# A change to a kernel

A Trainium2 kernel in Tile. Each change is traced through the code before it is run; then its result is given, and at the end why.

## The inputs

From the reference program:

~~~python
kernel_name = 'mk_cond_resid_d1_seqx_r2_c37050'
_drawn_inputs = setup_inputs
def setup_inputs(seed: int=0):
    np.random.seed(seed)
    _w = jnp.asarray
    def _rec_inputs():
        import jax
        import jax.numpy as jnp
        _rk = jax.random.key(seed)
        x = 7.22e-05 + 1 * jax.random.normal(jax.random.fold_in(_rk, 1), (8, 512, 1024), jnp.float32)
        _lenS = 512 - jax.random.randint(jax.random.fold_in(_rk, 7), (8,), 0, max(1, 512 // 4) + 1, jnp.int32)
        _lenS2 = 512 - jax.random.randint(jax.random.fold_in(_rk, 8), (8,), 0, max(1, 512 // 4) + 1, jnp.int32)
        cond_2048 = jax.random.bernoulli(jax.random.fold_in(_rk, 11), 0.5063, (8, 1024)).astype(jnp.float32)
        return (x, cond_2048)
    x, cond_2048 = _rec_inputs()
    def _L0_cond_setup():
        import jax, jax.numpy as jnp
        import numpy as np
        NH = 8
        NEG = -1e+30
        key = jax.random.key(seed)
        k1, k2, k3, k4 = jax.random.split(key, 4)
        B, D, T = (4, 512, 1024)
        x = jax.random.normal(k1, (B, D, T), dtype=jnp.float32)
        mask = jax.random.randint(k2, (B, T), 0, 2).astype(jnp.float32)
        lim = float(np.sqrt(6.0 / (D + D)))
        Wq = jax.random.uniform(k3, (D, D), dtype=jnp.float32, minval=-lim, maxval=lim)
        Wo = jax.random.uniform(k4, (D, D), dtype=jnp.float32, minval=-lim, maxval=lim)
        return {'x': x, 'mask': mask, 'Wq': Wq, 'Wo': Wo}
    _L0_cond_all = _L0_cond_setup()
    _L0_cond_in = {k: v for k, v in _L0_cond_all.items() if k in ('Wq', 'Wo')}
    del _L0_cond_all
    return {'x': x, 'cond_2048': cond_2048, 'L0_cond_Wq': _L0_cond_in['Wq'], 'L0_cond_Wo': _L0_cond_in['Wo']}
def setup_inputs(seed=0):
    import zlib
    import numpy as np
    out = dict(_drawn_inputs(seed))
    spreads = {}
    factors = {}
    for name, (base, spread) in spreads.items():
        noise = np.random.default_rng([zlib.crc32(name.encode()), seed]).standard_normal(out[name].shape)
        drawn = base * np.exp(spread * noise) if base else spread * noise
        out[name] = jnp.asarray(drawn.astype(out[name].dtype))
    for name, factor in factors.items():
        out[name] = (out[name] * factor).astype(out[name].dtype)
    return out
~~~

## The kernel

This version passes the check below. Parts that the changes do not touch are left out, as marked.

~~~python
import math
from collections import defaultdict, deque
from contextlib import ExitStack
import concourse.bass as bass
import concourse.tile as tile
from concourse import mybir
from concourse.masks import make_identity
from concourse._compat import with_exitstack
F32 = mybir.dt.float32
I32 = mybir.dt.int32
AF = mybir.ActivationFunctionType
ALU = mybir.AluOpType
AX = mybir.AxisListType
PSUM = bass.MemoryType.PSUM
DRAM = bass.MemoryType.DRAM
# ... lines 16 to 18 left out
Q = 32
SHORT = 544
LONG = 576
TINY = 1e-26
@with_exitstack
def attention_of_all_tokens(ctx, tc, x, mask, out, ident, wqT, woT):
    nc = tc.nc
    B, D, T = x.shape
    P = 128
    DK = D // NH
    SCALE = 1.0 / math.sqrt(DK)
    ND = D // P
    NT = T // P
    NB = 512
    NN = T // NB
    G = NB // P
    A = P // Q
    sb = ctx.enter_context(tc.tile_pool(name="gsb", bufs=2))
    ps = ctx.enter_context(tc.tile_pool(name="gps", bufs=2, space=PSUM))
    dr = ctx.enter_context(tc.tile_pool(name="gdr", bufs=2, space=DRAM))
    def bank(name):
        return ps.tile([P, NB], F32, tag="t", name=name, bufs=4)
    xs, cqs, ncs, npens = {}, {}, {}, {}
    def load_batch(b):
        xs[b] = []
# ... lines 44 to 64 left out
        nm = f"{b}_{pr}"
# ... lines 66 to 98 left out
    def spread(b, pr, h):
        if (b, pr) not in vds:
            return
        v4 = sb.tile([P, DK, T // Q], F32, tag="v4", name=f"v4_{b}_{pr}_{h}", bufs=2)
        for a in range(A):
            nc.sync.dma_start(
                v4[a * Q : (a + 1) * Q, :, :].rearrange("i (d j) b -> i d (j b)", d=2),
                vds[b, pr][h * DK : (h + 1) * DK, :].rearrange("(d i) n -> i d n", i=Q),
            )
        v4s[b, pr, h] = v4
    es, rs, sums, ris, tes, rbs, cTs, avs = {}, {}, {}, {}, {}, {}, {}, {}
    def scores(u):
        b, pr, h, c = u
        nm = "%d_%d_%d_%d" % u
# ... lines 113 to 136 left out
        b, pr, h, c = u
# ... lines 138 to 140 left out
    def invert(head):
        ris[head] = sb.tile([P, NT], F32, tag="ri", name="ri_%d_%d_%d" % head)
        nc.vector.reciprocal(ris[head], sums.pop(head))
    def shares(head):
        b, pr, h = head
        nm = "%d_%d_%d" % head
        ri = ris.pop(head)
        pt = bank(f"pr_{nm}")
# ... lines 149 to 151 left out
        row = dr.tile([NT, P], F32, tag="row", name=f"row_{nm}")
        nc.sync.dma_start(row, rt)
        if h == 0:
            rbs[b, pr] = sb.tile([P, T], F32, tag="rb", name=f"rb_{nm}", bufs=1)
# ... lines 156 to 159 left out
    def attend(head, part):
        b, pr, h = head
        nm = "%d_%d_%d" % head
# ... lines 163 to 165 left out
        av = avs[head]
# ... lines 167 to 179 left out
        rows = slice(h * DK, (h + 1) * DK)
# ... lines 181 to 186 left out
                sb.tile([P, NB], F32, tag="cT", name=f"cT_{nm}_{n}", bufs=10) for n in range(NN)
# ... lines 188 to 197 left out
        for n in range(NN):
            cols = slice(n * NB, (n + 1) * NB)
# ... lines 200 to 207 left out
    def output(b, ec, n):
        nm = f"{b}_{ec}_{n}"
        cols = slice(n * NB, (n + 1) * NB)
        xr = sb.tile([P, NB], F32, tag="xr", name=f"xr_{nm}")
        nc.sync.dma_start(xr, x[b, ec * P : (ec + 1) * P, cols])
        po = bank(f"po_{nm}")
# ... lines 214 to 228 left out
    with tc.manual_schedule():
# ... lines 230 to 235 left out
        last = None
        for i in range(len(heads) + 1):
            head = heads[i] if i < len(heads) else None
            before = heads[i - 1] if i else None
            if head:
# ... lines 241 to 245 left out
                elif pr == ND - 2 and b + 1 < B:
                    load_batch(b + 1)
                    load_mask(b + 1)
            for s in range(NT // 2):
                for c in (2 * s, 2 * s + 1):
                    if head:
                        scores((*head, c))
                    if last:
                        turn(last)
                        if last[3] == NT - 1:
                            invert(last[:3])
                    last = (*head, c) if head else None
                if s in (1, 2) and before:
                    attend(before, s - 1)
                    if s == 2 and order.index(before[:2]) + 1 < len(order):
                        spread(*order[order.index(before[:2]) + 1], before[2])
# ... lines 262 to 266 left out
                if s == 0 and before:
                    shares(before)
        while outs:
            outs.popleft()()
def attention_of_kept_tokens(ctx, tc, x, mask, wq, wo, out, ident, wqT, woT, verdict, flag):
    nc = tc.nc
    B, D, T = x.shape
    P = 128
    DK = D // NH
    SCALE = 1.0 / math.sqrt(DK)
    ND = D // P
    NT = T // P
    NB = 512
    NN = T // NB
    G = NB // P
    A = P // Q
    NQ = 4
    NC = -(-LONG // P)
    LAST = NC - 1
    LP = LAST * P
    W = NC * P
    assert LP < SHORT < LONG == LP + DK and DK == P // 2
    NK = KH = END = 0
    sizes, places = [], []
    heads = [slice(h * DK, (h + 1) * DK) for h in range(2)]
    def fit_to(n):
        nonlocal NK, KH, END
        NK, KH, END = n, n // 2, n - LP
        assert DK % END == 0
        sizes[:] = [P] * LAST + [END]
        places[:] = [slice(END + c * P, END + (c + 1) * P) for c in range(LAST)] + [slice(0, END)]
    sb = ctx.enter_context(tc.tile_pool(name="fsb", bufs=2))
    ps = ctx.enter_context(tc.tile_pool(name="fps", bufs=2, space=PSUM))
    dr = ctx.enter_context(tc.tile_pool(name="fdr", bufs=2, space=DRAM))
    keep = ctx.enter_context(tc.tile_pool(name="keep", bufs=1))
    quadrant = keep.tile([P, A], F32, name="quadrant")
    within = keep.tile([P, Q], F32, name="within")
    key = keep.tile([P, NC], F32, name="key")
    kept = keep.tile([P, B], F32, name="kept")
    origin = keep.tile([P, B, NT], I32, name="origin")
    placed = keep.tile([P, B, NT], F32, name="placed")
    block_origin = keep.tile([P, NT], I32, name="block_origin")
# ... lines 309 to 315 stand in the diff
    homes = [keep.tile([B * NT, P], F32, name=f"home_{i}") for i in range(2)]
    seen = {}
    ranks = dr.tile([B * NT, P], F32, name="ranks", bufs=1)
    rows_of_x = [dr.tile([T + 1, D], F32, name=f"xd_{b}", bufs=1) for b in range(B)]
    def bank(name, tag="t"):
        return ps.tile([P, NB], F32, tag=tag, name=name, bufs=2)
    weights = {}
    xs, xbars, xmeans, xins, xcs, searches = {}, {}, {}, {}, {}, {}
    stores = [[], []]
    def load_piece(b, r, d, queue=None):
        if r == 0 and d == 0:
            xs[b] = []
        if d == 0:
            xs[b].append(sb.tile([P, ND, NB], F32, tag="x", name=f"x_{b}_{r}", bufs=NN))
        rows = x[b, d * P : (d + 1) * P, r * NB : (r + 1) * NB]
        (queue or nc.sync).dma_start(xs[b][r][:, d, :], rows)
    def turn_first(i):
        n = T // NQ
        if i == 0:
            seen["xt"] = sb.tile([P, D // Q, T // A], F32, tag="whole", name="xt_0", bufs=2)
        xt = seen["xt"].rearrange("p k n -> p (k n)").rearrange("p (k c) -> p k c", c=P)
        xt = xt[:, i * n // Q : (i + 1) * n // Q, :]
        r, at = divmod(i * n, NB)
        nc.vector.transpose(
            xt.rearrange("p k (d f) -> p k d f", d=ND),
            xs[0][r][:, :, at : at + n].rearrange("p d (k t) -> p k d t", t=Q),
        )
        for a in range(A):
            rows = rows_of_x[0][:T, a * P : (a + 1) * P]
            to = rows.rearrange("(a k t) c -> a t k c", a=A, t=Q)[i]
            (nc.sync, nc.gpsimd)[a % 2].dma_start(to, xt[a * Q : (a + 1) * Q, :, :])
    def turn(b, i):
        n = T // NQ
        r, at = divmod(i * n, NB)
        xt = sb.tile([P, n // Q, P], F32, tag="xt", name=f"xt_{b}_{i}", bufs=2)
        nc.vector.transpose(
            xt.rearrange("p k (d f) -> p k d f", d=ND),
            xs[b][r][:, :, at : at + n].rearrange("p d (k t) -> p k d t", t=Q),
        )
        def store():
            for a in range(A):
                rows = rows_of_x[b][:T, a * P : (a + 1) * P]
                if b < B - 1:
                    to = rows.rearrange("(k a t) c -> a t k c", a=A, t=Q)[i]
                else:
                    to = rows.rearrange("(a k t) c -> a t k c", a=A, t=Q)[i]
                nc.sync.dma_start(to, xt[a * Q : (a + 1) * Q, :, :])
        stores[1].append(store)
    def end_rows(b, queue=None):
        (queue or nc.gpsimd).dma_start(rows_of_x[b][T : T + 1, :], seen["zero"])
    def add_features(b, i):
        r, d = divmod(i, ND)
        if i == 0:
            xbars[b] = (sb if b else keep).tile([P, ND, NN], F32, tag=f"xbar_{min(b, 1)}", name=f"xbar_{b}")
        junk = sb.tile([P, NB], F32, tag="junka", name=f"junka_{b}_{i}", bufs=1)
        nc.scalar.activation(junk, xs[b][r][:, d, :], AF.Copy, accum_out=xbars[b][:, d, r : r + 1])
    def mean_of(b):
        total = sb.tile([P, ND], F32, tag="total", name=f"total_{b}")
        nc.vector.tensor_tensor(total, xbars[b][:, :, 0], xbars[b][:, :, 1], ALU.add)
        xmeans[b] = sb.tile([P, ND, A], F32, tag="mean", name=f"mean_{b}")
        nc.vector.tensor_tensor(
            xmeans[b],
            total.unsqueeze(2).to_broadcast([P, ND, A]),
            quadrant.unsqueeze(1).to_broadcast([P, ND, A]),
            ALU.mult,
        )
    def place_ranks(b):
        rank = sb.tile([P, T], F32, tag="rank", name=f"rank_{b}", bufs=1)
# ... lines 384 to 395 left out
    def search(b, i):
        rank, found, source = searches[b]
        junk = sb.tile([P, T], F32, tag="junk", name=f"junk_{b}_{i}", bufs=1)
# ... lines 399 to 404 left out
    def gather(b, i):
# ... lines 406 to 408 left out
        xin = sb.tile([P, D], F32, tag="xin", name=f"xin_{b}_{i}", bufs=NC)
        nc.gpsimd.indirect_dma_start(
            out=xin[:n, :],
            out_offset=None,
            in_=rows_of_x[b],
            in_offset=bass.IndirectOffsetOnAxis(ap=searches[b][2][:n, i : i + 1], axis=0),
        )
        xins[b].append(xin)
    def collect(b, i, tag="t", copy=None):
        n = sizes[i]
        xin = xins[b][i]
        pt = bank(f"xc_{b}_{i}", tag)
# ... lines 421 to 429 left out
        xcs[b] = sb.tile([P, ND, NK + 1], F32, tag="xc", name=f"xc_{b}", bufs=2)
# ... lines 431 to 436 left out
    qTs, qms, vs, tops, biases, shares = {}, {}, {}, {}, {}, {}
    pqs = {}
    def place_queries(pair):
        b, pr = pair
# ... lines 441 to 443 left out
        b, pr = pair
        place_queries(pair)
        for hf in range(2):
# ... lines 447 to 456 left out
    def project(pair, cross):
        b, pr = pair
        if not cross:
            place_queries(pair)
        for d in range(ND):
            for r in range(2):
                rows = slice(r * DK, (r + 1) * DK)
                hf = r ^ cross
                n = KH + hf
                for h in range(2):
                    at = pr * P + h * DK
# ... lines 468 to 478 left out
    def take_queries(pair):
        b, pr = pair
# ... lines 481 to 488 left out
        qms[pair] = sb.tile([P, 1], F32, tag="qm", name=f"qm_{b}_{pr}", bufs=4)
        nc.vector.tensor_copy(qms[pair], hi[:, KH : KH + 1])
    def turn_values(pair):
        nm = "%d_%d" % pair
        qT = qTs[pair]
        v = vs[pair] = sb.tile([P, NC, P], F32, tag="v", name=f"v_{nm}", bufs=2)
        pts = [bank(f"v_{nm}_{h}") for h in range(2)]
        for c in range(NC):
            for r in range(2):
                to = slice(r * DK, (r + 1) * DK)
                at = c * P + r * DK
# ... lines 500 to 517 left out
    def top_of(pair, sq):
        nm = "%d_%d" % pair
        lengths = sb.tile([P, 2 * NC], F32, tag="len", name=f"len_{nm}")
        nc.vector.tensor_reduce(
            lengths,
            sq.rearrange("p c (h d) -> p (c h) d", h=2),
            axis=AX.X,
# ... lines 525 to 528 left out
    def bias_of(pair):
        b, pr = pair
        nm = f"{b}_{pr}"
        pt = bank(f"top_{nm}")
# ... lines 533 to 539 left out
        b, pr = pair
        nm = f"{b}_{pr}"
# ... lines 542 to 545 left out
        shares[pair] = share
    es, rbs, cTs, avs, begun = {}, {}, {}, {}, set()
    reader, gate = [None, None], [None]
    behind = mybir.DependencyInfo(mybir.DependencyClass.Sync, mybir.DependencyReason.DATA)
    def note(read):
        reader[0] = reader[0] or read.ins.name
# ... lines 552 to 554 left out
    def pass_gate(mm):
        if gate[0]:
            tc.add_manual_dep(mm.ins, gate[0], behind, reason="other row tiles' banks")
            gate[0] = None
    def scores(pair, c):
        qT, nm = qTs[pair], "%d_%d_%d" % (*pair, c)
        acc = sums[pair[1] % 2]
        if c < LAST:
            e = sb.tile([P, 2, 2, KH], F32, tag="e", name=f"e_{nm}", bufs=4)
            s = [ps.tile([P, 2, NB], F32, tag="s", name=f"s_{nm}_{h}") for h in range(2)]
            for hf in range(2):
                for h in range(2):
                    for r in range(2):
                        to = slice(r * DK, (r + 1) * DK)
                        at = c * P + r * DK
                        nc.tensor.matmul(
                            s[h][to, hf, :KH],
                            qT[heads[h], at : at + DK],
                            qT[heads[h], hf * KH : (hf + 1) * KH],
# ... lines 574 to 576 left out
            of = [t[:, :, :KH] for t in s]
        else:
            e = sb.tile([P, 2, KH], F32, tag="el", name=f"el_{nm}")
            s = ps.tile([P, 2, NB], F32, tag="s", name=f"s_{nm}")
            for h in range(2):
                for hf in range(2):
                    to = slice(hf * DK, (hf + 1) * DK)
                    nc.tensor.matmul(
                        s[to, h, :KH],
                        qT[heads[h], LP : LP + DK],
                        qT[heads[h], hf * KH : (hf + 1) * KH],
# ... lines 588 to 590 left out
            of = [s[:, h, :KH] for h in range(2)]
        for h in range(2):
            act = nc.scalar.activation(
# ... lines 594 to 598 left out
                accum_out=acc[:, h, c : c + 1],
# ... lines 600 to 603 left out
    def weigh(pair, c, cross):
        v, e = vs[pair], es[pair, c]
        first = (pair, c) not in begun
        begun.add((pair, c))
        if c == 0 and first:
            avs[pair] = [bank("av_%d_%d_%d" % (*pair, hf), "av") for hf in range(2)]
        for r in range(2):
            rows = slice(r * DK, (r + 1) * DK)
            hf = r ^ cross
            for h in range(2):
                mm = nc.tensor.matmul(
                    avs[pair][hf][heads[h], :KH],
                    v[rows, c, heads[h]],
                    e[rows, h, hf, :] if c < LAST else e[rows, h, :],
                    start=(c == 0 and first),
                    stop=(c == LAST),
                )
                pass_gate(mm)
    def weigh_behind(pair, before, c):
        cross = c in (2, 4)
        if c == 0:
            if before:
                weigh(before, LAST - 1, cross)
                weigh(before, LAST, cross)
            return
        if c > 1:
            weigh(pair, c - 2, cross)
        weigh(pair, c - 1, cross)
# ... lines 632 to 669 stand in the diff
        nc.vector.tensor_copy(inv[:, :, LAST], acc[:, :, LAST])
        return inv
    def invert(pair):
        b, pr = pair
        inverses(pair)
        ri = ris[pr % 2]
        rt = sb.tile([P, Q], F32, tag="rt", name=f"rt_{b}_{pr}")
        nc.vector.transpose(rt, ri)
        row = dr.tile([2, NC, A, Q], F32, tag="row", name=f"row_{b}_{pr}")
        for a in range(A):
            nc.sync.dma_start(
                row[:, :, a, :].rearrange("h c j -> (h c) j"), rt[a * Q : a * Q + 2 * NC, :]
            )
        rb = sb.tile([P, W], F32, tag="rb", name=f"rb_{b}_{pr}")
        for h in range(2):
            nc.sync.dma_start(
                rb[h * DK : (h + 1) * DK, :],
# ... lines 687 to 692 stand in the diff
        nc.vector.tensor_tensor(end, end, rb[:, LP + DK : W], ALU.add)
        nc.vector.tensor_tensor(lowest, lowest, end, ALU.min)
        nc.vector.tensor_scalar(end, end, TINY, None, ALU.max)
        nc.vector.reciprocal(end, end)
    def contexts(pair):
        sum_last(pair)
        cT, rb = cTs[pair], rbs.pop(pair)
        nc.vector.tensor_tensor(cT, cT, rb[:, :NK], ALU.mult)
        nc.vector.tensor_copy(cT[:, NK - 1 : NK], qms.pop(pair))
    ods, gs, wholes, pos = {}, {}, {}, {}
    def place_outputs(b):
        if b not in ods:
            ods[b] = dr.tile([NK, D], F32, tag="od", name=f"od_{b}")
        return ods[b]
    def output(b, i, k, of=2):
        n = sizes[i]
        parts = P // n
        w = D // parts
        if k == 0:
            pos[b, i] = sb.tile([P, D], F32, tag="oc", name=f"oc_{b}_{i}", bufs=NC)
        oc = pos[b, i]
        cols = slice(k * w // of, (k + 1) * w // of)
        po = bank(f"po_{b}_{i}_{k}")
        for pr in range(ND):
            for j in range(parts):
                nc.tensor.matmul(
                    po[j * n : (j + 1) * n, cols],
                    cTs[b, pr][:, i * P : i * P + n],
                    woT[:, pr, j * w + cols.start : j * w + cols.stop],
                    start=(pr == 0),
                    stop=(pr == ND - 1),
                )
        note(nc.scalar.copy(oc[:, cols], po[:, cols]))
        if k + 1 < of:
            return
# ... lines 728 to 766 stand in the diff
                nc.vector.tensor_copy(
                    block_origin[a * Q : (a + 1) * Q, j::A],
                    placed[j * Q : (j + 1) * Q, 0, a * (NT // A) : (a + 1) * (NT // A)],
                )
    def in_blocks(t):
        return t.rearrange("(k f) (a n) -> a f k n", f=Q, a=A)
    def load_rows(b, i):
        g = sb.tile([P, D], F32, tag="g", name=f"g_{b}_{i}", bufs=NT)
        if b:
            nc.sync.dma_start(g, rows_of_x[b][i * P : (i + 1) * P, :])
        else:
            rows = rows_of_x[b][:T, :].rearrange("(a n) c -> a n c", a=A)
            for a in range(A):
                nc.sync.dma_start(g[a * Q : (a + 1) * Q, :], rows[a, i * Q : (i + 1) * Q, :])
        gs[b, i] = g
    def finish_blocks(b, i):
        if i == 0:
            wholes[b] = sb.tile([P, D // Q, T // A], F32, tag="whole", name=f"whole_{b}", bufs=2)
        whole = wholes[b]
        nc.vector.transpose(
            whole.rearrange("p (d a) n -> p a d n", a=A)[:, :, :, i * Q : (i + 1) * Q],
            gs.pop((b, i)).rearrange("p (a d f) -> p a d f", a=A, d=ND),
        )
        n = NT if b + 3 < B else G
        if (i + 1) % n == 0:
            cols = slice((i + 1 - n) * Q, (i + 1) * Q)
            def store(a):
                nc.sync.dma_start(
# ... lines 795 to 812 stand in the diff
            out_offset=None,
            in_=ods[b],
            in_offset=bass.IndirectOffsetOnAxis(
# ... lines 816 to 832 stand in the diff
            store()
        stores[1] = stores[0][:n]
        stores[0] = stores[0][n:]
    pairs = [(b, pr) for b in range(B) for pr in range(ND)]
    def load_weights(w, nm, queue=None):
        ws = []
        for e in range(ND):
            t = sb.tile([P, D], F32, tag="g", name=f"{nm}_{e}", bufs=NT)
            (queue or nc.sync).dma_start(t, w[e * P : (e + 1) * P, :])
            ws.append(t)
        return ws
    def turn_keys(d, tag="t"):
        pt = bank(f"wq_t{d}", tag)
        for e in range(ND):
            for k in range(ND):
                at = k * P + d * Q
                nc.tensor.matmul(
                    pt[k * Q : (k + 1) * Q, e * P : (e + 1) * P],
                    weights["wq"][e][:, at : at + Q],
                    ident,
# ... lines 853 to 855 left out
        nc.scalar.copy(wqT[:, d, :], pt)
    def turn_outputs(d):
        pt = bank(f"wo_t{d}")
        for e in range(ND):
            nc.tensor.transpose(
                pt[:, e * P : (e + 1) * P], weights["wo"][e][:, d * P : (d + 1) * P], ident
            )
        nc.scalar.copy(
            woT[:, d, :].rearrange("p (a d f) -> p a d f", a=A, d=ND),
            pt.rearrange("p (d a f) -> p a d f", a=A, d=ND),
        )
    def early():
        BC = B * NT
        mrow = keep.tile([BC, P], F32, name="mrow")
        nc.sync.dma_start(mrow, mask.rearrange("b (c p) -> (b c) p", p=P))
        for r in range(NN):
# ... lines 872 to 874 left out
        seen["zero"] = keep.tile([1, D], F32, name="zero")
        nc.gpsimd.memset(seen["zero"], 0.0)
        end_rows(0, nc.scalar)
        make_identity(nc, ident)
        ones = keep.tile([P, P], F32, name="ones")
        nc.gpsimd.memset(ones, 1.0)
        upto = keep.tile([P, P], F32, name="upto")
        before = keep.tile([BC, B, NT], F32, name="before")
        same = keep.tile([BC, B], F32, name="same")
        def where(t, src, pattern, op, base, mult):
            nc.gpsimd.affine_select(
                t, src, pattern=pattern, compare_op=op, fill=0.0, base=base, channel_multiplier=mult
# ... lines 887 to 890 left out
        nc.gpsimd.tensor_copy(before, same.unsqueeze(2).to_broadcast([BC, B, NT]))
        where(before, before, [[NT, B], [1, NT]], ALU.is_gt, 0, -1)
        nc.gpsimd.iota(
            key, pattern=[[P, NC]], base=0, channel_multiplier=1, allow_small_or_imprecise_dtypes=True
        )
        for ri in ris:
            nc.gpsimd.memset(ri, 1.0)
        nc.vector.tensor_reduce(
            quadrant, ident.rearrange("p (a f) -> p a f", a=A), axis=AX.X, op=ALU.add
# ... lines 900 to 904 left out
        spread = keep.tile([BC, 2, P], F32, name="spread")
# ... lines 906 to 911 left out
        pt = bank("mcol_t")
# ... lines 913 to 915 left out
        pr = bank("rank_t")
# ... lines 917 to 923 left out
        rank = keep.tile([BC, P], F32, name="rank_row")
# ... lines 925 to 929 left out
        for r in range(NN):
            pt = bank(f"rank_{r}")
# ... lines 932 to 952 left out
        for i in range(NC):
            search(0, i)
        for i in range(ND):
            turn_keys(i, ("av", "t")[i % 2])
        for b in range(B):
            nc.vector.tensor_scalar(pads[:, b, :], key, kept[:, b : b + 1], None, ALU.is_ge)
        nc.vector.tensor_scalar(pens, pads, NEG, None, ALU.mult)
        seen.update(totals=totals, spread=spread, mcol=mcol, upto=upto, before=before)
    def load_mixed():
        BC = B * NT
        mids = slice(NT, (B - 1) * NT)
        by_rows = mask.rearrange("b (c p) -> b c p", p=P)
        by_blocks = mask[1 : B - 1].rearrange("b (a c q) -> a b c q", a=A, q=Q)
        mixed = seen["mixed"] = keep.tile([BC, P], F32, tag="mixed", name="mixed")
# ... lines 967 to 970 left out
    def rank_mixed():
        BC = B * NT
        mixed, totals, spread, mcol = (seen[k] for k in ("mixed", "totals", "spread", "mcol"))
        pt = bank("mixed_t")
        nc.tensor.transpose(pt[:, :BC], mixed, ident[:BC, :BC])
        nc.scalar.copy(mcol, pt[:, :BC])
        nc.vector.tensor_reduce(totals[:, 0:1], mixed, axis=AX.X, op=ALU.add)
        nc.vector.tensor_copy(spread[:, 0, :], totals[:, 0:1].to_broadcast([BC, P]))
        pr = bank("rank_mixed_t")
        nc.tensor.matmul(pr[:BC, :P], mcol, seen["upto"], start=True, stop=False)
        nc.tensor.matmul(
            pr[:BC, :P],
            seen["before"].rearrange("p b c -> p (b c)"),
            spread[:, 0, :],
# ... lines 985 to 987 left out
        rank = seen["rank"] = keep.tile([BC, P], F32, tag="mixed_rank", name="mixed_rank")
        note(nc.scalar.copy(rank, pr[:BC, :P]))
        nc.sync.dma_start(ranks, rank)
    def count_blanks():
        for c in range(LAST):
            nc.vector.tensor_scalar(blanks[:, :, c], kept, -1.0, float(NK), ALU.mult, ALU.add)
        nc.vector.tensor_scalar(
            blanks[:DK, :, LAST], kept[:DK, :], -1.0, float(KH), ALU.mult, ALU.add
        )
        nc.vector.tensor_scalar(blanks[:DK, :, LAST], blanks[:DK, :, LAST], 0.0, None, ALU.max)
        nc.vector.tensor_scalar(
            blanks[DK:P, :, LAST], kept[DK:P, :], -1.0, float(NK), ALU.mult, ALU.add
        )
        nc.vector.tensor_scalar(
            blanks[DK:P, :, LAST], blanks[DK:P, :, LAST], float(KH), None, ALU.min
        )
    def place_all():
        BC = B * NT
        mrow, rank = seen["mixed"], seen["rank"]
        home, wrap = homes
        nc.vector.tensor_scalar(home, rank, float(-NK), None, ALU.add)
        nc.vector.tensor_tensor(home, home, mrow, ALU.mult)
        nc.vector.tensor_scalar(home, home, float(NK - 1 + END), None, ALU.add)
        nc.vector.tensor_scalar(wrap, home, float(NK), float(-NK), ALU.is_ge, ALU.mult)
        nc.vector.tensor_tensor(home, home, wrap, ALU.add)
    def turn_places():
        BC = B * NT
        pt = bank("home_t")
# ... lines 1016 to 1021 stand in the diff
        def put(b, pr, c, task, *args, rank=0):
            todo[b, pr, c].append((rank, task, args))
        def squares(pair):
            held[pair] = square(pair)
        def bias_and_share(pair):
            bias_of(pair)
            blank_share(pair)
        for p, (b, pr) in enumerate(pairs[:-1]):
            ahead = pairs[p + 1]
            put(b, pr, 1, project, ahead, 1, rank=5)
            put(b, pr, 2, turn_values, ahead, rank=5)
            put(b, pr, 3, squares, ahead, rank=0)
            put(b, pr, 4, lambda pair: top_of(pair, held.pop(pair)), ahead, rank=0)
            put(b, pr, 4, bias_and_share, ahead, rank=4)
        for n in range(1, B):
# ... lines 1037 to 1043 left out
            else:
                b = n - 2
                if n == 2:
                    loads = [(0, 1, i) for i in range(NC)] + [(0, 2, i) for i in range(3)]
# ... lines 1048 to 1056 left out
                for i in range(NN * A):
                    put(*loads[i], load_piece, n, i // A, i % A)
                put(b, 2, 0, load_ranks, n)
                finds = takes = [(b + 1, 0, i) for i in range(NC)]
# ... lines 1061 to 1064 left out
            for i in range(NN * ND):
                put(*feats[i], add_features, n, i, rank=1)
            for i in range(NC):
# ... lines 1068 to 1072 left out
        for b in range(B - 1):
            nxt = b + 1
            if b < B - 3:
                for i in range(LAST - 1):
                    put(nxt, i + 1, 3, output, b, i, 0, rank=6)
                    put(nxt, i + 1, 4, output, b, i, 1, rank=6)
                put(nxt, 3, 4, output, b, LAST, 0, 1, rank=6.5)
                put(nxt + 1, 0, 3, output, b, LAST - 1, 0, rank=6)
                put(nxt + 1, 0, 4, output, b, LAST - 1, 1, rank=6)
                after = [(nxt + 1, i // NC, i % NC) for i in range(4 * NC)]
                firsts, slots = after[3:], after[6:]
                ends = [(1, 4), (2, 0), (2, 1), (2, 4), (3, 0), (3, 0), (3, 1), (3, 1)]
                ends = [(nxt + 1, *at) for at in ends]
            elif b == B - 3:
# ... lines 1087 to 1089 left out
                put(nxt, 2, 4, output, b, LAST, 0, 1, rank=6.5)
                put(nxt, 3, 3, output, b, 2, 0, 1, rank=6)
                put(nxt, 3, 4, output, b, 3, 0, 1, rank=6)
                firsts = [(nxt, 2 + i // NC, i % NC) for i in range(2, 2 + NT)]
                slots = [(nxt + 1, 0, i // 2) for i in range(NT)]
                ends = [(0, 2), (0, 4), (0, 4), (1, 0), (1, 1), (1, 1), (1, 2), (1, 4)]
                ends = [(nxt + 1, *at) for at in ends]
            else:
                put(nxt, 0, 4, output, b, 0, 0, 1, rank=6)
                put(nxt, 1, 3, output, b, 1, 0, 1, rank=6)
                put(nxt, 1, 4, output, b, 2, 0, 1, rank=6)
                put(nxt, 2, 3, output, b, 3, 0, 1, rank=6)
                put(nxt, 2, 3, output, b, LAST, 0, 1, rank=6.5)
                firsts = [(nxt, 1 + i // NC, i % NC) for i in range(NT)]
                slots = [(nxt, 2, 4)] * 2 + [(nxt, 3, i // 2) for i in range(NT - 2)]
                ends = [(nxt, 3, c) for c in (1, 1, 2, 2, 3, 3)]
            for i in range(NT):
                put(*firsts[i], load_rows, b, i, rank=1)
                put(*slots[i], fetch, b, i, rank=3)
# ... lines 1109 to 1130 stand in the diff
            gather(0, i)
        count_blanks()
        end_rows(1)
        for r in range(NN):
            for d in range(ND):
                load_piece(1, r, d, nc.gpsimd)
        load_mixed()
        put_mean(0)
        for i in range(NC):
            collect(0, i, ("t", "av")[i % 2], (nc.scalar.copy, None)[i % 2])
        weights["wo"] = load_weights(wo, "wo", nc.gpsimd)
        project_first(pairs[0])
        turn_values(pairs[0])
        top_of(pairs[0], square(pairs[0]))
        bias_of(pairs[0])
# ... lines 1146 to 1155 stand in the diff
            final = p + 1 == len(pairs)
            for c in range(NC):
                scores(pair, c)
                open_slot()
                if c == 0 and not final:
                    project(pairs[p + 1], 0)
# ... lines 1162 to 1179 stand in the diff
                    if rank >= 5:
                        task(*args)
                issue_stores(1 + (b == B - 1))
# ... lines 1183 to 1198 stand in the diff
        )
        nc.vector.tensor_reduce(worst[:, 1:2], lowest, axis=AX.X, op=ALU.min)
        nc.vector.tensor_tensor(worst[:, 0:1], worst[:, 0:1], worst[:, 1:2], ALU.min)
        pt = bank("worst_t")
        nc.tensor.transpose(pt[:1, :P], worst[:, 0:1], ident)
        one = sb.tile([1, 1], F32, tag="one", name="one")
# ... lines 1205 to 1213 stand in the diff
    nc = tc.nc
    P, ND, D = weights[0][1].shape
    sb = ctx.enter_context(tc.tile_pool(name="wsb", bufs=2 * ND))
    ps = ctx.enter_context(tc.tile_pool(name="wps", bufs=2, space=PSUM))
    for k, (w, wT) in enumerate(weights):
        rows = []
        for e in range(ND):
            t = sb.tile([P, D], F32, tag="w", name=f"w_{k}_{e}")
            nc.sync.dma_start(t, w[e * P : (e + 1) * P, :])
            rows.append(t)
        for d in range(ND):
            pt = ps.tile([P, D], F32, tag="wt", name=f"wt_{k}_{d}")
            for e in range(ND):
                nc.tensor.transpose(
                    pt[:, e * P : (e + 1) * P], rows[e][:, d * P : (d + 1) * P], ident
                )
            nc.scalar.copy(wT[:, d, :], pt)
@with_exitstack
def kernel_body(
    ctx: ExitStack,
    tc: tile.TileContext,
    x: bass.AP,
    mask: bass.AP,
    wq: bass.AP,
    wo: bass.AP,
    out: bass.AP,
):
    nc = tc.nc
    B, D, T = x.shape
    P = 128
    ND = D // P
    const = ctx.enter_context(tc.tile_pool(name="const", bufs=1))
    ident = const.tile([P, P], F32, name="ident")
    wqT = const.tile([P, ND, D], F32, name="wqT")
    woT = const.tile([P, ND, D], F32, name="woT")
    verdict = const.tile([P, 1], I32, name="verdict")
    flag = const.tile([1, 1], I32, name="flag")
    with ExitStack() as pools:
        early, late = attention_of_kept_tokens(
            pools, tc, x, mask, wq, wo, out, ident, wqT, woT, verdict, flag
# ... lines 1254 to 1256 left out
        fit = nc.values_load(verdict[0:1, 0:1], min_val=0, max_val=2 * T)
        with tc.If(fit < SHORT) as short:
            with tc.manual_schedule():
                late(SHORT)
        with short.Else():
# ... lines 1262 to 1265 left out
    with tc.If(again > 0):
        turn_all_weights(tc, [(wq, wqT), (wo, woT)], ident)
        attention_of_all_tokens(tc, x, mask, out, ident, wqT, woT)
_INS = ['x', 'cond_2048', 'L0_cond_Wq', 'L0_cond_Wo']
_OUTS = [((8, 512, 1024), 'float32')]
def kernel(**inputs):
# ... lines 1272 to 1278 left out
    for name in _INS:
        a = _np.ascontiguousarray(inputs[name])
        arrays[f"in_{name}_dram"] = a
        args.append(nc.dram_tensor(f"in_{name}_dram", a.shape, _mybir.dt.from_np(a.dtype), kind="ExternalInput").ap())
    for i, (shape, dtype) in enumerate(_OUTS):
        dt = _mybir.dt.from_np(_np.dtype(dtype))
        args.append(nc.dram_tensor(f"out_{i}_dram", shape, dt, kind="ExternalOutput").ap())
# ... lines 1286 to 1290 left out
~~~

## The check

Each version is built for the chip and then run in the instruction-level simulator with its race detector on. The run must end, and the outputs must be finite and agree with the reference within bounds. A version can fail by a data race, a semaphore race, a deadlock, NaN or inf, wrong values, a read of memory that it has not written, or a refusal by the build. The simulator fills memory that was never written with NaN and refuses most reads of bytes that still belong to an earlier tile. Tile gives a tile its slot at its first write; tiles of one tag take their slots in the order in which the code first writes them, while other ready work may be reordered; a deadlock over slots is found when the kernel is built.

## Change 1, to the kernel above

~~~diff
--- before.py
+++ after.py
@@ -309,7 +309,7 @@
     pads = keep.tile([P, B, NC], F32, name="pads")
     pens = keep.tile([P, B, NC], F32, name="pens")
     blanks = keep.tile([P, B, NC], F32, name="blanks")
-    low = keep.tile([P, 2, LAST], F32, name="low")
+    low = keep.tile([P, 2, NC], F32, name="low")
     lowest = keep.tile([P, DK], F32, name="lowest")
     sums = [keep.tile([P, 2, NC], F32, name=f"sums_{i}") for i in range(2)]
     ris = [keep.tile([P, Q], F32, name=f"ris_{i}") for i in range(2)]
@@ -632,38 +632,18 @@
     def place_contexts(pair):
         cTs[pair] = sb.tile([P, NK], F32, tag="cT", name="cT_%d_%d" % pair, bufs=2 * ND)
         return cTs[pair]
-    def end_values(pair):
+    def end_values(pair, copies=(nc.scalar.copy, nc.scalar.copy)):
         cT = place_contexts(pair)
         for hf, av in enumerate(avs.pop(pair)):
-            read = nc.scalar.copy(cT[:, hf * KH : (hf + 1) * KH], av[:, :KH])
+            read = copies[hf](cT[:, hf * KH : (hf + 1) * KH], av[:, :KH])
         note(read)
-    def end_values_last(pair):
-        cT = place_contexts(pair)
-        for hf, av in enumerate(avs.pop(pair)):
-            cols = slice(hf * KH, (hf + 1) * KH)
-            nc.vector.tensor_tensor(cT[:, cols], av[:, :KH], rbs[pair][:, cols], ALU.mult)
-        nc.vector.tensor_copy(cT[:, NK - 1 : NK], qms.pop(pair))
-    def spread(pair, inv):
-        rb = rbs[pair] = sb.tile([P, W], F32, tag="rb", name="rb_%d_%d" % pair)
-        for at, n in ((0, LAST), (LAST, 1)):
-            pt = bank("rb_%d_%d" % (pair[1], at))
-            for i in range(n):
-                for h in range(2):
-                    nc.tensor.matmul(
-                        pt[h * DK : (h + 1) * DK, i * P : (i + 1) * P],
-                        inv[:, h, at + i : at + i + 1].to_broadcast([P, DK]),
-                        ident,
-                        start=True,
-                        stop=True,
-                    )
-            nc.scalar.copy(rb[:, at * P : (at + n) * P], pt[:, : n * P])
     def inverses(pair):
         b, pr = pair
         acc, ri = sums[pr % 2], ris[pr % 2]
         nc.vector.tensor_tensor(
             acc, acc, shares.pop(pair).unsqueeze(1).to_broadcast([P, 2, NC]), ALU.add
         )
-        nc.vector.tensor_tensor(low, low, acc[:, :, :LAST], ALU.min)
+        nc.vector.tensor_tensor(low[:, :, :LAST], low[:, :, :LAST], acc[:, :, :LAST], ALU.min)
         nc.vector.tensor_scalar(acc[:, :, :LAST], acc[:, :, :LAST], TINY, None, ALU.max)
         inv = ri[:, : 2 * NC].rearrange("p (h c) -> p h c", h=2)
         nc.vector.reciprocal(inv[:, :, :LAST], acc[:, :, :LAST])
@@ -687,6 +667,32 @@
                 row[h].rearrange("c a j -> (c a j)").partition_broadcast(DK),
             )
         rbs[pair] = rb
+    def invert_tokens(pair):
+        b, pr = pair
+        n = max(Q, END)
+        acc = sums[pr % 2]
+        nc.vector.tensor_tensor(
+            acc, acc, shares.pop(pair).unsqueeze(1).to_broadcast([P, 2, NC]), ALU.add
+        )
+        far = sb.tile([P, 2], F32, tag="far", name=f"far_{b}_{pr}")
+        nc.vector.tensor_copy(far[:n, :], acc[DK : DK + n, :, LAST])
+        nc.vector.tensor_tensor(acc[:n, :, LAST], acc[:n, :, LAST], far[:n, :], ALU.add)
+        nc.vector.tensor_scalar(
+            acc[:n, :, LAST],
+            acc[:n, :, LAST],
+            seen["others"][:n, 0:1],
+            seen["others"][:n, 1:2],
+            ALU.mult,
+            ALU.add,
+        )
+        inv = ris[pr % 2][:, : 2 * NC].rearrange("p (h c) -> p h c", h=2)
+        nc.vector.tensor_scalar(inv, acc, TINY, None, ALU.max)
+        nc.vector.reciprocal(inv, inv)
+        cT = cTs[pair]
+        nc.vector.tensor_copy(cT[:, NK - 1 : NK], qms.pop(pair))
+        nc.vector.tensor_tensor(low[:, :, :LAST], low[:, :, :LAST], acc[:, :, :LAST], ALU.min)
+        nc.vector.tensor_tensor(low[:n, :, LAST], low[:n, :, LAST], acc[:n, :, LAST], ALU.min)
+        invs[pair] = inv.rearrange("p h c -> p c h")
     def sum_last(pair):
         rb = rbs[pair]
         end = rb[:, LP : LP + DK]
@@ -728,39 +734,98 @@
         od = place_outputs(b)
         for j in range(parts):
             nc.gpsimd.dma_start(od[places[i], j * w : (j + 1) * w], oc[j * n : (j + 1) * n, :w])
-    partials = {}
-    def plain(pr):
-        return woT[:, pr, :].rearrange("p (a d f) -> p d a f", a=A, d=ND)
-    def as_plain(t):
-        return t.rearrange("p (d a f) -> p d a f", a=A, d=ND)
+    invs, toks, picked, picks, woP = {}, {}, {}, {}, []
+    def load_homes():
+        row = seen["home_row"]
+        home = seen["home"] = sb.tile([P, T], F32, tag="rank", name="home_spread", bufs=1)
+        nc.sync.dma_start(home, row.rearrange("c p -> (c p)").partition_broadcast(P))
+    def pick(c, r):
+        if (0, 0) not in picks:
+            firsts = sb.tile([P, ND, NK + 1], F32, tag="xc", name="picks", bufs=2)
+            firsts = firsts.rearrange("p d n -> p (d n)")
+            at = 0
+            for k in (0, LAST, *range(1, LAST)):
+                n = NB - (k % LAST) * P
+                picks[k, 0] = firsts[:, at : at + n]
+                at += n
+            for k in range(NC):
+                picks[k, 1] = sb.tile([P, D], F32, tag="xin", name=f"pick_{k}", bufs=NC)
+        at = (c % LAST) * P if r == 0 else 0
+        nc.vector.tensor_scalar(
+            picks[c, r],
+            seen["home"][:, r * NB + at : (r + 1) * NB],
+            seen["slot"][:, c : c + 1],
+            None,
+            ALU.is_equal,
+        )
+    def plain_outputs(pr):
+        w = sb.tile([P, D], F32, tag="oc", name=f"woP_{pr}", bufs=NC)
+        nc.vector.tensor_copy(
+            w.rearrange("p (d a f) -> p d a f", a=A, d=ND),
+            woT[:, pr, :].rearrange("p (a d f) -> p d a f", a=A, d=ND),
+        )
+        woP.append(w)
+    def turn_contexts(pair, tags=("t", "t")):
+        nm = "%d_%d" % pair
+        cT, inv = cTs.pop(pair), invs.pop(pair)
+        tok = toks[pair] = sb.tile([P, W], F32, tag="rb", name=f"tok_{nm}")
+        tok = toks[pair] = tok.rearrange("p (c h d) -> p c h d", c=NC, h=2)
+        pts = [bank(f"tok_{nm}_{i}", tag) for i, tag in enumerate(tags)]
+        for c in range(NC):
+            n = sizes[c]
+            pt = pts[c // LAST][:n, c % LAST * P : (c % LAST + 1) * P]
+            nc.tensor.transpose(pt, cT[:, c * P : c * P + n], ident)
+        nc.vector.tensor_tensor(
+            tok[:, :LAST],
+            pts[0].rearrange("p (c h d) -> p c h d", c=LAST, h=2),
+            inv[:, :LAST].unsqueeze(3).to_broadcast([P, LAST, 2, DK]),
+            ALU.mult,
+        )
+        nc.vector.tensor_tensor(
+            tok[:END, LAST],
+            pts[1][:END, :P].rearrange("p (h d) -> p h d", h=2),
+            inv[:END, LAST].unsqueeze(2).to_broadcast([END, 2, DK]),
+            ALU.mult,
+        )
+    def select(pair, r, tag="t"):
+        nm = "%d_%d" % pair
+        if r == 0:
+            kind = (("xt", 2), ("xt", 2), ("junk", 1), ("rank", 1))[pair[1]]
+            picked[pair[1]] = sb.tile([P, T], F32, tag=kind[0], name=f"picked_{nm}", bufs=kind[1])
+        pt = bank(f"picked_{nm}_{r}", tag)
+        for c in range(NC):
+            n = sizes[c]
+            at = (c % LAST) * P if r == 0 else 0
+            nc.tensor.matmul(
+                pt[:, at:],
+                toks[pair][:n, c].rearrange("p h d -> p (h d)"),
+                picks[c, r][:n, :],
+                start=(c == 0),
+                stop=(c == LAST),
+            )
+        h = NB // 2
+        to = picked[pair[1]][:, r * NB : (r + 1) * NB]
+        nc.scalar.copy(to[:, :h], pt[:, :h])
+        nc.vector.tensor_copy(to[:, h:], pt[:, h:])
+    def add_output(b, r, d, prs, pt):
+        for pr in prs:
+            nc.tensor.matmul(
+                pt,
+                woP[pr][:, d * P : (d + 1) * P],
+                picked[pr][:, r * NB : (r + 1) * NB],
+                start=(pr == prs[0]),
+                stop=(pr == prs[-1]),
+            )
+        xr = xs[b][r][:, d, :]
+        nc.vector.tensor_tensor(xr, pt, xr, ALU.add)
     def begin_output(b, i):
-        n = sizes[i]
-        po = bank(f"pa_{b}_{i}")
-        for pr in range(ND - 1):
-            nc.tensor.matmul(
-                as_plain(po[:n, :]),
-                cTs[b, pr][:, i * P : i * P + n],
-                plain(pr),
-                start=(pr == 0),
-                stop=(pr == ND - 2),
-            )
-        pa = sb.tile([P, D], F32, tag="xin", name=f"pa_{b}_{i}", bufs=NC)
-        note(nc.scalar.copy(pa[:n, :], po[:n, :]))
-        partials[i] = pa
-    def end_output(b, i, tag):
-        n = sizes[i]
-        od = place_outputs(b)
-        po = bank(f"po_{b}_{i}", tag)
-        nc.tensor.matmul(
-            as_plain(po[:n, :]),
-            cTs[b, ND - 1][:, i * P : i * P + n],
-            plain(ND - 1),
-            start=True,
-            stop=True,
-        )
-        oc = sb.tile([P, D], F32, tag="oc", name=f"oc_{b}_{i}", bufs=NC)
-        nc.vector.tensor_tensor(oc[:n, :], po[:n, :], partials[i][:n, :], ALU.add)
-        nc.sync.dma_start(od[places[i], :], oc[:n, :])
+        add_output(b, i // ND, i % ND, range(ND - 1), bank(f"part_{i}"))
+    def end_output(b, i, pt):
+        r, d = divmod(i, ND)
+        add_output(b, r, d, [ND - 1], pt)
+        (nc.sync, nc.scalar)[i % 2].dma_start(
+            out[b, d * P : (d + 1) * P, r * NB : (r + 1) * NB], xs[b][r][:, d, :]
+        )
     def place_blocks():
         for a in range(A):
             for j in range(A):
@@ -795,18 +860,6 @@
                     in_blocks(out[b])[a][:, :, cols], whole[a * Q : (a + 1) * Q, :, cols]
                 )
             stores[0].extend(lambda a=a: store(a) for a in range(A))
-    def fetch_last(b):
-        for i in range(NT):
-            tag, bufs = ("xin", NC) if i < NC else ("g", NT)
-            g = sb.tile([P, D], F32, tag=tag, name=f"g_{b}_{i}", bufs=bufs)
-            rows = min(NK, END + (i + 1) * P)
-            nc.gpsimd.indirect_dma_start(
-                out=g,
-                out_offset=None,
-                in_=ods[b][0:rows, :],
-                in_offset=bass.IndirectOffsetOnAxis(ap=origin[:, b, i : i + 1], axis=0),
-            )
-            gs[b, i] = g
     def fetch(b, i):
         nc.gpsimd.indirect_dma_start(
             out=gs[b, i],
@@ -816,17 +869,6 @@
                 ap=origin[:, b, i : i + 1] if b else block_origin[:, i : i + 1], axis=0
             ),
             compute_op=ALU.add,
-        )
-    def finish_tokens(b, i):
-        r, at = divmod(i * P, NB)
-        xr = xs[b][r][:, :, at : at + P]
-        pt = bank(f"o_{b}_{i}", ("t", "av")[i % 2])
-        for d in range(ND):
-            cols = slice(d * P, (d + 1) * P)
-            nc.tensor.transpose(pt[:, cols], gs[b, i][:, cols], ident)
-        nc.vector.tensor_tensor(xr, pt.rearrange("p (d t) -> p d t", d=ND), xr, ALU.add)
-        nc.scalar.dma_start(
-            out[b, :, i * P : (i + 1) * P].rearrange("(d p) t -> p d t", d=ND), xr
         )
     def issue_stores(n=1):
         for store in stores[1]:
@@ -1016,6 +1058,9 @@
         nc.tensor.transpose(pt[:, :BC], homes[0], ident[:BC, :BC])
         nc.vector.tensor_copy(placed, pt[:, :BC].rearrange("p (b c) -> p b c", c=NT))
         nc.vector.tensor_copy(origin, placed)
+    def store_homes():
+        row = seen["home_row"] = dr.tile([NT, P], F32, name="home_row", bufs=1)
+        nc.sync.dma_start(row, homes[0][(B - 1) * NT :, :])
     def plan():
         todo = defaultdict(list)
         held = {}
@@ -1109,22 +1154,45 @@
             for i, at in enumerate(ends):
                 put(*at, finish_blocks, b, i, rank=2 if b + 2 < B else 8)
         last = B - 1
-        for i in range(LAST):
-            put(last, 3, 1 + i, begin_output, last, i, rank=7)
+        for p in range(2):
+            put(last, p + 1, 3, turn_contexts, (last, p), rank=7)
+            for r in range(NN):
+                put(last, p + 1, 4, select, (last, p), r, rank=7)
+        put(last, 3, 1, turn_contexts, (last, 2), rank=7)
+        for r in range(NN):
+            put(last, 3, 2, select, (last, 2), r, rank=7)
+        for i in range(5):
+            put(last, 3, 3 + i // 3, begin_output, last, i, rank=8)
+        for i, at in enumerate(((2, 2), (2, 4), (3, 0), (3, 1))):
+            put(last, *at, plain_outputs, i, rank=3.5)
+        put(last - 1, 2, 0, load_homes, rank=3)
+        for i in range(2 * NC):
+            put(last - 1 + i // 8, 3 * (i < 8), 1 + i // 2 if i < 8 else 1, pick, i % NC, i // NC, rank=3.5)
         for d in range(ND):
             put(0, 3, 3 + d // 2, turn_outputs, d, rank=7)
         put(0, 0, 3, rank_mixed, rank=7)
         put(0, 0, 4, load_ranks, 1)
         put(0, 1, 1, place_all, rank=1)
         put(0, 1, 3, turn_places, rank=7)
+        put(0, 1, 4, store_homes)
+        put(0, 2, 0, number_slots)
         for b in range(2, B):
             put(0, 2, b % NC, end_rows, b, rank=2)
         put(0, 2, 2, place_blocks, rank=0)
         return todo
+    def number_slots():
+        slot = seen["slot"] = sb.tile([P, NC], F32, tag="slot", name="slot")
+        others = seen["others"] = sb.tile([P, 2], F32, tag="others", name="others")
+        nc.gpsimd.iota(
+            slot, pattern=[[P, NC]], base=END, channel_multiplier=1, allow_small_or_imprecise_dtypes=True
+        )
+        nc.gpsimd.tensor_scalar(slot[:, LAST:], slot[:, LAST:], float(-END - LP), None, ALU.add)
+        nc.gpsimd.tensor_scalar(others[:, 1:2], slot[:, LAST:], float(END - 1), None, ALU.is_equal)
+        nc.gpsimd.tensor_scalar(others[:, 0:1], others[:, 1:2], -1.0, 1.0, ALU.mult, ALU.add)
     def late(n):
         fit_to(n)
-        ods.clear()
-        begun.clear()
+        for kept_on in (ods, begun, picks, woP):
+            kept_on.clear()
         reader[:] = None, None
         mean_of(0)
         for i in range(NC):
@@ -1146,10 +1214,8 @@
         blank_share(pairs[0])
         todo = plan()
         settled = defaultdict(list)
-        for p in range(len(pairs) - 2):
-            short = {len(pairs) - 5: (p + 1, 4), len(pairs) - 3: (p + 1, 4)}
-            settled[short.get(p, (p + 2, 1))].append(pairs[p])
-        inv = None
+        for p in range(len(pairs) - ND):
+            settled[(p + 1, 3) if p == len(pairs) - ND - 1 else (p + 2, 1)].append(pairs[p])
         for p, pair in enumerate(pairs):
             b, pr = pair
             before = pairs[p - 1] if p else None
@@ -1162,18 +1228,14 @@
                 weigh_behind(pair, before, c)
                 if c == 0 and before:
                     end_values(before)
-                    if final:
-                        inv = inverses(before)
+                    if before[0] == B - 1:
+                        invert_tokens(before)
                     else:
                         invert(before)
                 tasks = sorted(todo[b, pr, c], key=lambda t: t[0])
                 for rank, task, args in tasks:
                     if rank < 5:
                         task(*args)
-                if final and c == 0:
-                    spread(before, inv)
-                elif final and c == 1:
-                    contexts(before)
                 for earlier in settled[p, c]:
                     contexts(earlier)
                 for rank, task, args in tasks:
@@ -1183,16 +1245,24 @@
         last = pairs[-1]
         open_slot()
         weigh_behind(None, last, 0)
-        spread(last, inverses(last))
-        begin_output(B - 1, LAST)
-        sum_last(last)
-        end_values_last(last)
-        for j, i in enumerate((0, LAST, *range(1, LAST))):
-            end_output(B - 1, i, ("t", "av")[j % 2])
+        end_values(last, (nc.scalar.copy, nc.vector.tensor_copy))
+        invert_tokens(last)
+        begin_output(B - 1, 5)
+        begin_output(B - 1, 6)
+        turn_contexts(last, ("av", "av"))
+        begin_output(B - 1, 7)
         for i in range(NT - 2, NT):
             finish_blocks(B - 2, i)
         while stores[0] or stores[1]:
             issue_stores()
+        for r in range(NN):
+            select(last, r, "av")
+            for d in range(ND):
+                if d % 2:
+                    pt = bank(f"end_{r}_{d}")
+                else:
+                    pt = ps.tile([P, 2, NB], F32, tag="s", name=f"end_{r}_{d}")[:, 0, :]
+                end_output(B - 1, r * ND + d, pt)
         worst = sb.tile([P, 2], F32, tag="worst", name="worst")
         nc.vector.tensor_reduce(
             worst[:, 0:1], low.rearrange("p h c -> p (h c)"), axis=AX.X, op=ALU.min
@@ -1205,9 +1275,6 @@
         nc.vector.tensor_reduce(one, pt[:1, :P], axis=AX.X, op=ALU.min)
         nc.vector.tensor_scalar(one, one, TINY, None, ALU.is_lt)
         nc.vector.tensor_copy(flag, one)
-        fetch_last(B - 1)
-        for i in range(NT):
-            finish_tokens(B - 1, i)
     return early, late
 @with_exitstack
 def turn_all_weights(ctx, tc, weights, ident):
~~~

### Trace

1. The hunks in order.
- `low` grows from `[P, 2, LAST]` to `[P, 2, NC]`.
- `end_values` takes a copy engine per half. `end_values_last` and the old `spread` go. `inverses` restricts `low` to `:LAST`.
- `invert_tokens` is new: `far`, `sums`, `ris`, `low`, `cTs`, `invs`.
- `load_homes` (tag `rank`), `pick` (tags `xc`, `xin`), `plain_outputs` (`oc`), `turn_contexts` (`rb`, banks `t`/`av`), `select` (`xt`, `junk`, `rank`) and `add_output` (in place on `xs`) are new. `begin_output` and `end_output` are rewritten.
- `fetch_last` and `finish_tokens` go.
- `store_homes`, `number_slots`, plan entries, the clears in `late`, the `settled` rule and the tail are new or changed.

2. Slot numbering. `home` for an unkept token is `NK-1+END`, wrapped by `-NK` to `END-1`. `slot[p,c] = END + 128c + p`, and the last column becomes `p`. This matches `places`: chunk c starts at `END+c*P`, the last chunk at 0. Slot `END-1` is row `END-1` of chunk 4, token `LP+END-1 = NK-1`, the mean column. The numbering agrees for 544 (END 32) and 576 (END 64).

3. Does cutting the picks lose tokens? For r=0, chunk c keeps columns from `(c % 4)*128`. A token of compacted rank at least 128c sits at position at least 128c, so nothing is lost. Chunk 4 uses at=0, which dropped tokens need. The widths 512+512+384+256+128 = 1792 fit in `4*(544+1)` = 2180 floats. In `select`, c=0 starts over all 512 columns and c=4 stops over all 512, so every column is defined.

4. Who writes before each read? `store_homes` at (0,1,4) follows `place_all` at (0,1,1). `load_homes` is at (6,2,0). The picks run at (6,3,1..4) for i=0..7 and (7,0,1) for i=8,9. `number_slots` at (0,2,0) precedes both. `home_row` has no tag, but `rows_of_x` and `homes` hold several live tiles under bufs=1 by name, so names separate them and there is no clash with tag `row`. `low` now has column LAST; its initial fill is in left-out lines. The printed accesses do not show it partial.

5. Slots, as a deadlock question. `xc` has 2: batch 7's tile must exist before `project` at (6,3,0), and batch 6's last projection is at (6,2,1), so `picks` at (6,3,1) takes a free slot. `xin` has 5: batch 7's five are collected by then. `oc` has 5: the order is oc0, oc1, oc2, woP_0, oc3, oc4, woP_1, woP_2, woP_3. Four stay held, and the `output` tiles free after their DMA, so all first writes find slots. `rank` serves `home` until (7,0,1), then `picked[3]` at the tail. `rb` has 2 and each `tok` is read in the next slot. `xt` holds `picked` 0 and 1 after the last turn. No cycle appears.

6. Inverses. At p=29, 30 and 31, c=0, `before[0] == 7` calls `invert_tokens`; p=28 still inverts (6,3). `contexts` of pairs[27] is at (28,3), ahead of `output` at (7,0,4). `ris[pr%2]` of (7,0) is read by `turn_contexts` at (7,1,3) and overwritten at (7,3,0). (7,2) is read at (7,3,1). Each is in time.

7. Arithmetic of chunk 4. `acc` rows 0..63 hold one half and 64..127 the other. `far` brings 64.. to 0.. (n = 32 or 64), after which both inputs start at partition 0. `others` is (0,1) at row END-1 and (1,0) elsewhere, so that row has divisor 1 and the column put in from `qms` passes unscaled. Unused rows of `tok` chunk 4 are never read, since both operands use `[:n]`.

8. Could a padded token give 0 times inf in `select`? Its divisor is clamped at TINY, and `low` would flag the whole kernel were it below TINY. The flag already takes the minimum over padded rows in the passing kernel.

9. Operands. `tok[:, :LAST]` reads one PSUM input, and the `inv` operand has three free dims, within the three-dimensional patterns the Trainium skill gives for tensor_tensor. `far`, `slot` and `others` are SBUF; GpSimd touches no PSUM. The transposes output `[n,128]` in one bank. PSUM tags total 2+2+4 = 8 banks, unchanged.

10. `select` lets ScalarE and VectorE both read one bank. The Trainium skill's PSUM page calls even read with read a collision. Both reads are of one tile, where Tile orders any same-bank pair of two engines. `end_values(last, ...)` uses separate banks for its halves.

11. Output. `woP` undoes the (a d f) order of `woT`. The product `woP[pr][:, d block]` by `picked[pr]` yields natural features by tokens, added to `xs[7][r][:, d, :]`: first pr 0..2, then pr 3. begin 0..4 run at (7,3,3..4) and 5..7 in the tail, so all eight precede the end passes. Appended `woP` entries 0..2 exist by (7,3,0). The DMA out follows the second add on the same tile.

12. Row tiles and the gate. At c=4 `cross` is true, so rows 64.. write bank hf=0. The final `weigh_behind(None, last, 0)` has rows 0.. write hf=0. The old `begin_output(3)` noted a read in that interval for the gate; the new one notes none. `open_slot` is left out, so whether the final gate is armed is not printed. Between the two writes PE now runs `begin_output` 3 and 4, six matmuls of K=128 and 512 columns that occupy every row group. The TensorE page says matmuls start and complete in program order, so an overlap of the two row tiles is physically shut out, though no semaphore states it.

13. `select` accumulates K=128 and then K=32 or 64 in one bank. Both start at row 0, so they share row group 0 and stay in order.

14. Weighing: numbering, slots, divisors and operands close. The riskiest access is the final `weigh` into the `av` banks without a noted read, closed by the full-array matmuls between. A data race there remains the chief doubt; the forecast is a pass.

Verdict before the run: it passes the check (chance of passing: 66 in 100).

### Result

The version failed with a data race.

~~~text
PsumBankConflict: PSUM bank conflict (core 0): PE WRITE(av_7_3_0_8769) and the earlier PE WRITE(av_7_3_0_8769) both use PSUM bank 3, partitions 0-31, and nothing orders them: the earlier instruction is PE instruction #4622 and engine PE is only synchronized with PE instructions through #4615. PSUM collision: two Tensor Engine matmuls from different row tiles (stationary operands at SBUF partitions 64 and 0, tiling mode 64x64) write the same PSUM bank quadrant (partitions 0-63 and 0-63) without ordering. The PE array runs different row tiles of one tiling mode concurrently; on trn2 this is NRT error 1004 (PSUM_COLLISION) at 4 or more fp32 columns per matmul and silently wrong sums at 1-2 columns.
Prior Instruction I-8896 :  PE Matmult out=[dt.float32@av_7_3_0_8769_set:[[512, 64], [1, 272]]] in=[dt.float32@e_7_3_3_8842_set+69632:[[1088, 64], [1, 272]], dt.float32@v_7_3_8569_set+41344:[[640, 64], [1, 64]]] start_tensor_calc=False stop_tensor_calc=False tile_size=(64, 64) tile_position=(64, 0) 
Current Instruction I-8910 :  PE Matmult out=[dt.float32@av_7_3_0_8769_set:[[512, 64], [1, 272]]] in=[dt.float32@e_7_3_3_8842_set:[[1088, 64], [1, 272]], dt.float32@v_7_3_8569_set+384:[[640, 64], [1, 64]]] start_tensor_calc=False stop_tensor_calc=False tile_size=(64, 64) tile_position=(0, 0) 
~~~

## Trying a fix

Step 12 finds it: #4622 (I-8896, partitions 64 up) and I-8910 (partitions 0 up) write `av_7_3_0`, with PE synchronized only through #4615. Its full-array matmuls supply no wait. `add_output` must `note` its PSUM read, as the old `begin_output` did, for the final `pass_gate`.

~~~diff
--- before.py
+++ after.py
@@ -818,5 +818,5 @@
             )
         xr = xs[b][r][:, d, :]
-        nc.vector.tensor_tensor(xr, pt, xr, ALU.add)
+        note(nc.vector.tensor_tensor(xr, pt, xr, ALU.add))
     def begin_output(b, i):
         add_output(b, i // ND, i % ND, range(ND - 1), bank(f"part_{i}"))
~~~

The add of `begin_output(7, 3)` waits for matmuls issued after I-8896, and the first matmul of the final `weigh` then waits for that add. The noted reads of slot 3 also follow that slot's `weigh`, so its next gate stays sound. No tile or bank is added, and each dependency points backward. The risks are the left-out `open_slot` and a fault in the tail that the race hid; a pass is likelier than not. Chance of passing: 77 in 100.

The patched version passed the check.

The pass confirms that the noted add cures the fault by supplying a real wait; that it reaches the final gate through the unprinted `open_slot` is likely, and the forecast states it as fact. The order gives up letting that `weigh` start before VectorE's add. Notes from `end_output` feed no later `weigh`. The race had hidden no other fault in this check. The patched version was not run on a chip.

## Why change 1 failed

Queue order on the TensorEngine does not order different row tiles of one tiling mode that write one bank quadrant. The message states this, and the Trainium skill's PSUM page leaves that synchronization to software. Before the change, the noted copy of `begin_output` at (7,3,4) very likely supplied it. Harm on a chip is unclear: six full-array matmuls lie in between, but no rule given makes them a separator.

The trace in hindsight. Step 12 reached the right place and went wrong at the close: "an overlap of the two row tiles is physically shut out, though no semaphore states it". It let program order and K=128 matmuls count as ordering. The code's own reason string, "other row tiles' banks", says what the gate is for. The same step had recorded that the old `begin_output(3)` noted a read and the new one notes none, which pointed to this failure before the run, even with `open_slot` unprinted.

Step 14 then rested the pass on that close, though it kept a data race there as the chief doubt. The recounts of steps 3 and 5 (1792 of 2180 floats, the `oc` order) hold.

To carry over. When a change rewrites a task whose PSUM read fed a manual gate between matmuls of different row tiles, check that a read which waits for the earlier row tile's matmuls is still registered before the next row-tile switch on the same bank, or that another real dependency orders the two. PE issue order and intervening matmuls are no substitute for that dependency.
